# A change to a kernel

A Trainium2 kernel in raw Bass. Each change is traced through the code before it is run; then its result is given, and at the end why.

## The inputs

The reference program's inputs, by name, type and shape:

~~~text
x: float32 [4, 512, 512]
ctx_1024: float32 [4, 512, 256]
L0_xattn_in_proj_w: float32 [512, 256]
L0_xattn_conv_w: float32 [512, 1, 4]
L0_xattn_conv_b: float32 [512]
L0_xattn_x_proj_w: float32 [48, 512]
L0_xattn_dt_proj_w: float32 [512, 16]
L0_xattn_dt_proj_b: float32 [512]
L0_xattn_A_log: float32 [512, 16]
L0_xattn_D: float32 [512]
L0_ffn_gate_w: float32 [16, 512]
L0_ffn_sgate_w: float32 [1, 512]
L0_ffn_w13: float32 [16, 704, 512]
L0_ffn_w2: float32 [16, 512, 352]
L0_ffn_shared_gate_up_w: float32 [2816, 512]
L0_ffn_shared_down_w: float32 [512, 1408]
L1_xattn_in_proj_w: float32 [512, 256]
L1_xattn_conv_w: float32 [512, 4]
L1_xattn_conv_b: float32 [512]
L1_xattn_x_proj_w: float32 [48, 512]
L1_xattn_dt_proj_w: float32 [512, 16]
L1_xattn_dt_proj_b: float32 [512]
L1_xattn_A_log: float32 [512, 16]
L1_xattn_D: float32 [512]
L1_ffn_w_gate: float32 [2048, 512]
L1_ffn_w_up: float32 [2048, 512]
L1_ffn_w_down: float32 [512, 2048]
~~~

## The kernel

This version passes the check below. Parts that the changes do not touch are left out, as marked.

~~~python
import concourse.bass as bass
from concourse import mybir
from contextlib import ExitStack
F32 = mybir.dt.float32
F16 = mybir.dt.float16
BF16 = mybir.dt.bfloat16
I32 = mybir.dt.int32
U32 = mybir.dt.uint32
ALU = mybir.AluOpType
ACT = mybir.ActivationFunctionType
AX = mybir.AxisListType
ds = bass.ds
P = 128
B, L, H = 4, 512, 512
T = B * L
TT = T // P
DM = 256
DI, NS, DC, DR = 512, 16, 4, 16
KC = DI // P
HC = KC // 2
HK = H // P
E, TOPK, IE = 16, 4, 352
# ... lines 23 to 33 left out
R = 4
# ... lines 35 to 38 left out
STEPS = 2 * NS
# ... lines 40 to 42 left out
class Mem:
    def __init__(self, nc, ctx, tag):
        self.nc, self.ctx, self.tag, self.sems = nc, ctx, tag, []
    def sb(self, name, shape, dt=F32):
        return self.ctx.enter_context(self.nc.sbuf_tensor(f"{self.tag}_{name}", shape, dt))
    def ps(self, name, shape, dt=F32):
        return self.ctx.enter_context(self.nc.psum_tensor(f"{self.tag}_{name}", shape, dt))
    def sem(self, name):
        self.sems.append(self.ctx.enter_context(self.nc.semaphore(f"{self.tag}_{name}")))
        return self.sems[-1]
    def clear(self):
        with self.nc.Block() as block:
            @block.sync
            def _(sp):
# ... lines 57 to 65 stand in the diff
        self.w_x = m.sb("w_x", [P, KC, 96 + DR])
        self.w_up = m.sb("w_up", [P, DI])
        self.cw = m.sb("cw", [P, KC, DC])
        self.cb = m.sb("cb", [P, KC])
        self.db = m.sb("db", [P, KC])
        self.alog = m.sb("alog", [P, KC, NS])
        self.A = m.sb("A", [P, KC, NS])
        self.Dv = m.sb("Dv", [P, KC])
        self.ident = m.sb("ident", [P, P])
        self.U = m.sb("U", [P, dbl, KC, L])
        self.dlt = m.sb("dlt", [P, dbl, KC, L])
# ... lines 77 to 83 stand in the diff
        if alone:
            self.diagD = m.sb("diagD", [P, KC, P])
            self.pair = m.sb("pair", [P, 2, HC, L])
        if not alone:
            self.acc = self.hs[:, 0:2, :, :].rearrange("p a b t -> p (a b) t")
            self.tmp = self.hs[:, 2:4, :, :].rearrange("p a b t -> p (a b) t")
# ... lines 90 to 99 stand in the diff
        self.a_neg = m.sem("a_neg")
        self.diag_rdy = m.sem("diag_rdy")
        self.in_rdy = m.sem("in_rdy")
# ... lines 103 to 109 left out
        self.ar_rdy = m.sem("ar_rdy")
        self.e_rdy = m.sem("e_rdy")
        self.t_rdy = m.sem("t_rdy")
# ... lines 113 to 120 stand in the diff
        self.prod_done = m.sem("prod_done")
        self.acc_done = m.sem("acc_done")
        self.pair_done = m.sem("pair_done")
        self.sum_done = m.sem("sum_done")
        self.y_init = m.sem("y_init")
        self.y_out = m.sem("y_out")
        self.y_dram = m.sem("y_dram")
    def load(self, sp):
        d, l = self.d, self.l
        for dst, src in [(self.ident[:], d["ident"]), (self.sel[:], d["sel"]),
# ... lines 131 to 137 left out
    def load_ctx(self, sp, b):
        if b:
            sp.wait_ge(self.in_rdy, KC * b)
        sp.dma_start(self.cx[:], self.d["ctxT"].rearrange("(k p) n -> p k n", p=P)[:, :, b * L:(b + 1) * L])\
          .then_inc(self.cx_in, 16)
    def store_y(self, sp, y_ssm, b):
        if self.alone:
            sp.wait_ge(self.y_out, 2 * b + 2)
        else:
            sp.wait_ge(self.acc_done, (b + 1) * STEPS + R)
        sp.dma_start(y_ssm[b * L:(b + 1) * L, :].rearrange("(k p) n -> p k n", p=P),
                     self.U[:, b % self.dbl, :, :]).then_inc(self.y_dram, 16)
    def pe_start(self, pe):
        if self.alone:
            pe.sem_inc(self.sum_done, 1)
        pe.wait_ge(self.loaded, 160)
    def pe_in(self, pe, b, c):
        nc, g = self.nc, b * KC + c
        pe.wait_ge(self.cx_in, 16 * (b + 1))
        if c >= 2:
            pe.wait_ge(self.conv_v, 3 * (g - 1))
# ... lines 159 to 165 stand in the diff
        mm.then_inc(self.in_rdy, 1)
    def pe_x(self, pe, b):
        pe.wait_ge(self.u_rdy, b + 1)
        for c in range(KC):
            mm = self.nc.tensor.matmul(self.pw[0][0:96 + DR, :], self.w_x[:, c, :], self.U[:, b % self.dbl, c, :],
                                       start=(c == 0), stop=(c == KC - 1))
        mm.then_inc(self.xp_rdy, 1)
    def pe_dt(self, pe, b, c):
        pe.wait_ge(self.dts_rdy, b + 1)
        if c == 1:
            pe.wait_ge(self.bc_split, 5 * (b + 1))
        if c >= 2:
# ... lines 178 to 202 stand in the diff
        nc = self.nc
        act.wait_ge(self.loaded, 160)
# ... lines 205 to 211 stand in the diff
        act.wait_ge(self.in_rdy, b * KC + c + 1)
        if b:
            act.wait_ge(self.d_step, 3 * b)
            if not self.alone:
                act.wait_ge(self.acc_done, b * STEPS + R)
        self.nc.scalar.activation(self.acc[:, c, :], self.pw[c % 2][:], ACT.Identity,
                                  bias=self.cb[:, c:c + 1], scale=self.cw[:, c, DC - 1:DC]).then_inc(self.conv_a, 1)
    def act_u(self, act, b):
        act.wait_ge(self.conv_v, 3 * KC * (b + 1))
        if b >= self.dbl:
            act.wait_ge(self.y_dram, 16 * (b - self.dbl + 1))
        self.nc.scalar.activation(self.U[:, b % self.dbl, :, :], self.acc, ACT.Silu).then_inc(self.u_rdy, 1)
    def act_dt(self, act, b):
        act.wait_ge(self.xp_rdy, b + 1)
        self.nc.scalar.copy(self.low[96:96 + DR, :], self.pw[0][96:96 + DR, :]).then_inc(self.dts_rdy, 1)
    def act_z(self, act, b, c):
# ... lines 228 to 230 left out
        nc.scalar.activation(self.acc[:, c, :], self.pw[(c + 1) % 2][:], ACT.Abs, bias=self.db[:, c:c + 1])
        nc.scalar.activation(self.dlt[:, b % self.dbl, c, :], self.pw[(c + 1) % 2][:], ACT.Relu,
                             bias=self.db[:, c:c + 1]).then_inc(self.ar_rdy, 1)
    def act_e(self, act, b):
        act.wait_ge(self.ar_rdy, (b + 1) * KC)
        self.nc.scalar.activation(self.acc, self.acc, ACT.Exp, scale=-1.0).then_inc(self.e_rdy, 1)
# ... lines 237 to 249 stand in the diff
            ex = nc.scalar.activation(self.dA[:, q, k, 1:L], self.dlt[:, b % self.dbl, c, 1:L], ACT.Exp,
                                      scale=self.A[:, c, ds(n, 1)])
        ex.then_inc(self.exp_rdy, 1)
# ... lines 253 to 259 stand in the diff
        dve.wait_ge(self.loaded, 160)
        for c in range(KC if self.alone else 0):
# ... lines 262 to 268 stand in the diff
        dve.wait_ge(self.conv_a, g + 1)
        for t in range(1, DC):
            if t > 1:
                dve.wait_ge(self.conv_v, 3 * g + t - 1)
            self.nc.vector.scalar_tensor_tensor(
                out=acc[:, c, t:L], in0=self.pw[c % 2][:, 0:L - t], scalar=cw[:, c, DC - 1 - t:DC - t],
                in1=acc[:, c, t:L], op0=ALU.mult, op1=ALU.add).then_inc(self.conv_v, 1)
    def dve_split(self, dve, b):
        V, q, part, rest, ps = self.nc.vector, 5 * b, self.bc3[:, b % self.dbl, :], self.low[64:96, :], self.pw[0]
        dve.wait_ge(self.xp_rdy, b + 1)
        V.tensor_copy(part, ps[0:96, :]).then_inc(self.bc_split, 1)
        dve.wait_ge(self.bc_split, q + 1)
        V.tensor_tensor(rest, ps[64:96, :], part[64:96, :], ALU.subtract).then_inc(self.bc_split, 1)
        V.tensor_tensor(part[32:64, :], ps[32:64, :], part[32:64, :], ALU.subtract).then_inc(self.bc_split, 1)
# ... lines 283 to 292 left out
    def dve_delta(self, dve, b):
        V, D_ = self.nc.vector, self.dlt[:, b % self.dbl, :, :]
        dve.wait_ge(self.q_rdy, b + 1)
        V.tensor_tensor(D_, D_, self.acc, ALU.add).then_inc(self.d_step, 1)
        dve.wait_ge(self.d_step, 3 * b + 1)
        dve.wait_ge(self.ln_rdy, b + 1)
        V.tensor_tensor(D_, D_, self.tmp, ALU.add).then_inc(self.d_step, 1)
        dve.wait_ge(self.d_step, 3 * b + 2)
        V.tensor_tensor(self.du[:, b % self.dbl, :, :], D_, self.U[:, b % self.dbl, :, :], ALU.mult)\
# ... lines 302 to 318 stand in the diff
        if self.alone:
            pool.sem_inc(self.pair_done, 2)
        else:
            pool.sem_inc(self.acc_done, R)
    def pool_pair(self, pool, p, j):
        pool.wait_ge(self.prod_done, 2 * p + 2 + R)
        if not isinstance(p, int) or p:
            pool.wait_ge(self.sum_done, p)
        self.nc.gpsimd.tensor_tensor(self.pair[:, j // 2, :, :], self.hs[:, j, :, :], self.hs[:, j + 1, :, :],
                                     ALU.add).then_inc(self.pair_done, 1)
    def pool_y_init(self, pool, b):
        U = self.U[:, b % self.dbl, :, :]
        pool.wait_ge(self.d_step, 3 * (b + 1))
        self.nc.gpsimd.tensor_tensor(U, U, self.Dv[:].unsqueeze(2).to_broadcast([P, KC, L]), ALU.mult)\
            .then_inc(self.y_init, 1)
        pool.wait_ge(self.y_init, b + 1)
    def pool_add(self, pool, b, half, s, j):
        Y = self.U[:, b % self.dbl, half * HC:(half + 1) * HC, :]
        pool.wait_ge(self.prod_done, s + 1 + R)
        pool.wait_ge(self.acc_done, s + R)
# ... lines 339 to 352 stand in the diff
        whi = m.sb("whi", [P, 2, CW], F16)
        wlo = m.sb("wlo", [P, 2, CW], F16)
# ... lines 355 to 360 left out
        with nc.Block() as block:
            @block.sync
            def _(sp):
                S.load(sp)
                S.load_ctx(sp, 0)
                def w_load(k, i):
                    sp.dma_start(wst[:, k, :], d["w_all"][:, ds(i * (2 * CW) + k * CW, CW)]).then_inc(w_in[k], 16)
                def w_store(k, i, n):
                    sp.wait_ge(lo_rdy, n)
                    sp.dma_start(d["w_hi"][:, ds(i * (2 * CW) + k * CW, CW)], whi[:, k, :]).then_inc(w_out[k], 16)
                    sp.dma_start(d["w_lo"][:, ds(i * (2 * CW) + k * CW, CW)], wlo[:, k, :]).then_inc(w_out[k], 16)
# ... lines 372 to 383 left out
                sp.wait_ge(S.y_dram, 16 * B)
            @block.tensor
            def _(pe):
                S.pe_start(pe)
                def prologue(b, at):
                    if at == 0 or at == 3:
                        for c in range(2):
                            S.pe_in(pe, b, c + (2 if at else 0))
                    if at == 7:
                        S.pe_x(pe, b)
                    if at == 9 or at == 11:
                        for c in range(2):
                            S.pe_dt(pe, b, c + (2 if at == 11 else 0))
# ... lines 397 to 422 stand in the diff
                for b in range(B):
# ... lines 424 to 430 stand in the diff
                def prologue(b, at):
                    for c in range(2):
                        if at == 1 or at == 4:
                            S.act_conv(act, b, c + (2 if at == 4 else 0))
                        if at == 4 and c == 1 and b + 1 < B:
                            S.load_ctx(act, b + 1)
                        if at == 10 or at == 12:
                            S.act_z(act, b, c + (2 if at == 12 else 0))
                    if at == 6:
                        S.act_u(act, b)
                    if at == 8:
                        S.act_dt(act, b)
                    if at == 12:
                        S.act_e(act, b)
                    if at == 14:
                        S.act_ln(act, b)
                def hi(k, i):
                    act.wait_ge(w_in[k], 16 * i + 16)
                    if not isinstance(i, int) or i:
                        act.wait_ge(w_out[k], 32 * i)
                    nc.scalar.activation(whi[:, k, :], wst[:, k, :], ACT.Copy, scale=WS).then_inc(hi_rdy, 1)
                def scan(b, half):
# ... lines 453 to 459 stand in the diff
                                S.store_y(act, y_ssm, b - 1)
                        if n % 2 == 0:
                            hi(n // 2, s0 // R)
                        if b + 1 < B:
# ... lines 464 to 470 stand in the diff
                                prologue(b + 1, n + R)
# ... lines 472 to 478 stand in the diff
                    prologue(0, at)
                for b in range(B):
                    scan(b, 0)
                    scan(b, 1)
                S.act_y(act, B - 1, 1)
                S.store_y(act, y_ssm, B - 1)
            @block.vector
            def _(dve):
                S.dve_start(dve)
                def prologue(b, at):
                    if at == 2 or at == 5:
                        for c in range(2):
                            S.dve_conv(dve, b, c + (2 if at == 5 else 0))
                    if at == 8:
                        S.dve_split(dve, b)
                    if at == 13:
                        S.dve_t(dve, b)
                    if at == 15:
                        S.dve_delta(dve, b)
                def lo(k, i):
                    dve.wait_ge(hi_rdy, 2 * i + (k + 1))
                    if not isinstance(i, int) or i:
                        dve.wait_ge(w_out[k], 32 * i)
                    nc.vector.scalar_tensor_tensor(out=wlo[:, k, :], in0=wst[:, k, :], scalar=WS, in1=whi[:, k, :],
                                                   op0=ALU.mult, op1=ALU.subtract).then_inc(lo_rdy, 1)
                def scan(b, half):
                    s0, p0 = b * STEPS + half * NS, (b * STEPS + half * NS) // 2
                    dve.wait_ge(S.d_step, 3 * (b + 1))
                    for n in range(R):
                        S.dve_step(dve, b, half, s0 + n, p0 + n // 2, n)
                        if n % 2:
                            lo(n // 2, s0 // R)
                        if b + 1 < B:
                            prologue(b + 1, n + R * half)
                    if half:
                        for n in range(R, NS):
                            S.dve_step(dve, b, half, s0 + n, p0 + n // 2, n % R)
                            if n % 2:
                                lo(n % R // 2, (s0 + n) // R)
                            if b + 1 < B:
                                prologue(b + 1, n + R)
# ... lines 520 to 543 left out
def gate(nc, l, d, X, y_ssm, r):
    with ExitStack() as ctx:
        m = Mem(nc, ctx, f"gate{l}")
        ident = m.sb("ident", [P, P])
# ... lines 548 to 562 left out
        y_in = [m.sem(f"y_in{i}") for i in range(B)]
# ... lines 564 to 579 left out
        with nc.Block() as block:
            @block.sync
            def _(sp):
                sp.dma_start(ident[:], d["ident"]).then_inc(loaded, 16)
# ... lines 584 to 592 left out
            def _(dve):
# ... lines 594 to 602 left out
                nc.vector.scalar_tensor_tensor(out=nmr[:, 0, :], in0=mv[:, :, 0], scalar=-1.0, in1=rstd[:, 0, :],
                                               op0=ALU.mult, op1=ALU.mult).then_inc(ln_rdy, 1)
# ... lines 605 to 618 left out
                def layernorm(b):
# ... lines 620 to 623 left out
                    nc.vector.scalar_tensor_tensor(out=nmr[:, 1, own], in0=r["mv"][:, own, 0], scalar=-1.0,
                                                   in1=rstd[:, 1, own], op0=ALU.mult, op1=ALU.mult).then_inc(ln_rdy, 1)
                    dve.wait_ge(ln_rdy, b + 2)
                    for c in range(KC):
# ... lines 628 to 631 left out
                        nc.vector.tensor_scalar(xn[:, i % 4, :], X[:, i, :], rstd[:, 1, i:i + 1], nmr[:, 1, i:i + 1],
                                                ALU.mult, ALU.add).then_inc(xn_rdy, 1)
# ... lines 634 to 641 left out
            def _(act):
# ... lines 643 to 656 left out
                def evac(b):
                    for c in range(KC):
# ... lines 659 to 662 left out
                        nc.scalar.copy(xT[:, i % 4, :, :], pn[i % 2][:]).then_inc(xT_rdy, 1)
                if l == 0:
# ... lines 665 to 671 left out
                    nc.scalar.copy(r["logit"][:], plog[:, :, 0:E + 1]).then_inc(lg_out, 1)
            @block.gpsimd
            def _(pool):
                for i in range(TT):
                    pool.wait_ge(y_in[i // KC], 16)
                    pool.wait_ge(g_rdy, i + 1)
                    nc.gpsimd.tensor_tensor(Y[:, i, :], Y[:, i, :], G[:, i, :], ALU.mult).then_inc(yg_rdy, 1)
            @block.tensor
            def _(pe):
# ... lines 681 to 690 left out
                def router(b):
# ... lines 692 to 699 left out
                    for t in range(KC):
                        i = b * KC + t
                        pe.wait_ge(xT_rdy, i + 1)
                        for k in range(HK):
                            mm = nc.tensor.matmul(plog[:, i, 0:E + 1], xT[:, i % 4, k, :], wr[:, k, :],
                                                  start=(k == 0), stop=(k == HK - 1))
                        mm.then_inc(lg_rdy, 1)
# ... lines 707 to 714 left out
def routing(nc, d, r):
    with ExitStack() as ctx:
# ... lines 717 to 762 left out
        with nc.Block() as block:
# ... lines 764 to 776 left out
            def _(dve):
# ... lines 778 to 786 left out
                V.tensor_tensor(ex[:], logit, mx[:].unsqueeze(2).to_broadcast([P, TT, E]), ALU.subtract).then_inc(mx_rdy, 1)
# ... lines 788 to 820 left out
                for k in range(TOPK):
                    q = V.tensor_tensor(oh[:, k, :, :], oh[:, k, :, :], base[:], ALU.mult)
# ... lines 823 to 832 left out
                for g in range(TT * TOPK):
# ... lines 834 to 837 left out
                    V.tensor_scalar(ohs[:, g % 4, :], col[:, 0:NSTEP], stf[:, i, k:k + 1], tok[:, i:i + 1],
                                    ALU.is_equal, ALU.mult).then_inc(oh_rdy, 1)
                own(V.tensor_tensor(scm[:], start[0:1, :].unsqueeze(1).to_broadcast([1, NSTEP, E]),
                                    col[0:1, 0:NSTEP].unsqueeze(2).to_broadcast([1, NSTEP, E]), ALU.is_le))
# ... lines 842 to 844 left out
                own(V.tensor_tensor(scm[:], scm[:], turn[:].unsqueeze(1).to_broadcast([1, NSTEP, E]), ALU.mult))
# ... lines 846 to 861 left out
                    nc.tensor.matmul(pi[:], ohp[:, g % 4, :], ohs[:, g % 4, :], start=(g == 0),
                                     stop=(g == G - 1)).then_inc(oh_used, 1)
# ... lines 864 to 870 stand in the diff
        xg = m.sb("xg", [P, 2, H])
        ist = m.sb("ist", [P, 2], U32)
# ... lines 873 to 880 left out
        px = m.ps("px", [P, HK, P])
        ph = m.ps("ph", [P, 3, P])
        pg = m.ps("pg", [P, IE])
        pu = m.ps("pu", [P, IE])
        py = m.ps("py", [P, H])
# ... lines 886 to 905 left out
        PRO = 4
        PER = PRO + STEPS
        assert B * PER == NALL
        def halves(eng, one, b, h):
            g0, s0 = b * PER + PRO + h * NS, b * STEPS + h * NS
            change = g0 + R - 2 < NA <= g0 + NS - 3
# ... lines 912 to 919 left out
        with nc.Block() as block:
            @block.sync
            def _(sp):
                S.load(sp)
                S.load_ctx(sp, 0)
                for n in range(NEX):
                    e = E + n if n < NSH else n - NSH
                    if n >= WR:
                        f = sp.value_load(r["first"][0:1, n - WR + 1:n - WR + 2], min_val=1, max_val=NALL)
                        sp.wait_ge(y_rdy, f)
                        sp.sem_inc(w_free, 1)
# ... lines 931 to 935 left out
                    sp.sem_inc(w_rdy, 1)
                sp.wait_ge(S.y_dram, 16 * B)
            @block.gpsimd
            def _(pool):
                S.pool_start(pool)
                def fetch(g, j):
                    nc.gpsimd.tensor_copy(ist[:, j:j + 1], r["idx"][:, ds(g, 1)]).then_inc(ix_rdy, 1)
                    pool.wait_ge(ix_rdy, g + 1)
                    pool.sem_inc(ix_seen, 1)
# ... lines 945 to 952 left out
                for b in range(B):
                    def one(half, g, g2, s, p, n, j, routed):
# ... lines 955 to 958 left out
                        if not (isinstance(n, int) and s == b * STEPS):
                            last = 0 if isinstance(n, int) and n == 0 else half
# ... lines 961 to 972 left out
            def _(pe):
# ... lines 974 to 984 left out
                def down(g):
# ... lines 986 to 989 left out
                    for q, (_, n) in enumerate(ICH):
                        for z, (ht, W) in enumerate(((hth, Wh), (hth, Wl), (htl, Wh))):
                            mm = nc.tensor.matmul(py[:], ht[0:n, q, :], w_of(W, w, n, o + q * H, H),
                                                  start=(q == 0 and z == 0), stop=(q == 2 and z == 2))
                    mm.then_inc(y_rdy, 1)
# ... lines 995 to 1001 left out
                def up(g):
                    w = slot_of(g)
                    n = pe.value_load(r["tab"][0:1, 0, ds(g, 1)], min_val=1, max_val=NEX)
                    pe.wait_ge(xl_rdy, g + 1)
                    pe.wait_ge(w_rdy, n)
                    for k in range(HK):
                        for xt, W, z in ((xth, Wh, 0), (xth, Wl, 1), (xtl, Wh, 2)):
                            for ps, o in ((pg, 0), (pu, IE)):
                                mm = nc.tensor.matmul(ps[:], xt[:, k, :], w_of(W, w, P, k * 2 * IE + o, IE),
                                                      start=(k == 0 and z == 0), stop=(k == HK - 1 and z == 2))
                    mm.then_inc(gu_rdy, 1)
                def down_before(g):
                    if not isinstance(g, int) or g >= 2:
                        down(g - 2)
                def second(g):
                    if not isinstance(g, int) or g >= 1:
# ... lines 1018 to 1020 left out
                for b in range(B):
# ... lines 1022 to 1038 left out
                            S.pe_dt(pe, b, 2)
                            S.pe_dt(pe, b, 3)
                    def one(h, g, g2, s, p, n, j, routed):
# ... lines 1042 to 1050 stand in the diff
                h_transpose(NALL - 1)
                down(NALL - 1)
            @block.scalar
            def _(act):
# ... lines 1055 to 1057 left out
                def h_hi(g):
                    act.wait_ge(th_rdy, g + 1)
                    nc.scalar.copy(hth[:, 0:2, :], ph[:, 0:2, :])
                    nc.scalar.copy(hth[0:96, 2, :], ph[0:96, 2, :]).then_inc(hth_rdy, 1)
# ... lines 1062 to 1064 left out
                def y_store(g, j):
                    act.wait_ge(py_read, g + 1)
                    act.dma_start(r["y_d"][ds(g * P - NA * P, P), :], yo[:, j, :]).then_inc(y_st[j], 16)
                def late(g, j, routed):
                    if not isinstance(g, int) or g >= 1:
# ... lines 1070 to 1074 left out
                for b in range(B):
                    for at in range(PRO):
# ... lines 1077 to 1083 left out
                        if at == 1:
                            S.act_conv(act, b, 2)
                            S.act_conv(act, b, 3)
                            if b + 1 < B:
# ... lines 1088 to 1099 left out
                            S.act_e(act, b)
                            S.act_ln(act, b)
                    def one(h, g, g2, s, p, n, j, routed):
# ... lines 1103 to 1110 stand in the diff
                for j in range(2):
                    y_store(NALL - 2 + j, j)
                S.store_y(act, y_ssm, B - 1)
# ... lines 1114 to 1116 left out
            def _(dve):
                def x_lo(g):
                    dve.wait_ge(xh_rdy, g + 1)
                    nc.vector.scalar_tensor_tensor(out=xtl[:], in0=px[:], scalar=XS, in1=xth[:],
                                                   op0=ALU.mult, op1=ALU.subtract).then_inc(xl_rdy, 1)
# ... lines 1122 to 1126 left out
                def silu_up(g):
                    dve.wait_ge(sg_rdy, g + 1)
                    nc.vector.scalar_tensor_tensor(out=sg[:], in0=sg[:], scalar=1.0, in1=pg[:],
                                                   op0=ALU.add, op1=ALU.mult).then_inc(gt_rdy, 1)
                    dve.wait_ge(gt_rdy, g + 1)
                    nc.vector.scalar_tensor_tensor(out=hh[:], in0=pu[:], scalar=0.5 * HS / (XS * WS) ** 2, in1=sg[:],
                                                   op0=ALU.mult, op1=ALU.mult).then_inc(hh_rdy, 1)
                def y(g, g2, j, routed):
                    if not routed:
                        t = dve.value_load(r["tab"][0:1, 2, ds(g, 1)], min_val=0, max_val=TT - 1)
                    dve.wait_ge(y_rdy, g + 1)
                    if routed:
                        if not isinstance(g, int) or g >= NA + 2:
                            dve.wait_ge(y_st[j], 16 * g2 - 16 * (NA // 2))
                        nc.vector.tensor_scalar(yo[:, j, :], py[:], 1.0 / (HS * WS), None, ALU.mult).then_inc(py_read, 1)
                        return
                    if not isinstance(g, int) or g:
                        dve.wait_ge(py_read, g)
                    xs = X[:, ds(t, 1), :].rearrange("p o n -> p (o n)")
                    nc.vector.scalar_tensor_tensor(out=xs, in0=py[:], scalar=sigs[:, ds(t, 1)], in1=xs,
                                                   op0=ALU.mult, op1=ALU.add).then_inc(py_read, 1)
                def y_before(g, g2, j, routed):
                    if not isinstance(g, int) or g >= 2:
                        y(g - 2, g2 - 1, j, routed)
                nc.vector.tensor_scalar(sigs[:], r["sig"][:], 1.0 / (HS * WS), None, ALU.mult).then_inc(sg_scl, 1)
                S.dve_start(dve)
                dve.wait_ge(sg_scl, 1)
                for b in range(B):
                    for at in range(PRO):
# ... lines 1156 to 1168 left out
                            S.dve_split(dve, b)
                        if at == 3:
                            S.dve_t(dve, b)
# ... lines 1172 to 1177 stand in the diff
                        silu_up(g)
                    halves(dve, one, b, 0)
                    halves(dve, one, b, 1)
# ... lines 1181 to 1186 left out
def combine(nc, d, r, X, Wq, wsc):
    with ExitStack() as ctx:
# ... lines 1189 to 1192 left out
        W = m.sb("W", [P, NP, IF])
# ... lines 1194 to 1198 left out
        pa = m.ps("pa", [P, 4])
# ... lines 1200 to 1213 left out
        with nc.Block() as block:
# ... lines 1215 to 1249 left out
            def _(dve):
# ... lines 1251 to 1260 left out
                def scales():
                    dve.wait_ge(all_rdy, 1)
                    V.tensor_scalar(wsc[:], pa[:, 0:3], 1.0 / (H * IF), EPS, ALU.mult, ALU.add).then_inc(sc_rdy, 1)
# ... lines 1264 to 1268 left out
                for g in range(TT * TOPK):
# ... lines 1270 to 1273 left out
                    V.scalar_tensor_tensor(out=X[:, i, :], in0=yr[:, g % NR, :], scalar=r["w8"][:, i, k:k + 1],
                                           in1=X[:, i, :], op0=ALU.mult, op1=ALU.add).then_inc(used, 1)
# ... lines 1276 to 1284 left out
def quant_ffn(nc, d, r, X, Wq, wsc, out):
    with ExitStack() as ctx:
        m = Mem(nc, ctx, "ffn")
        ident = m.sb("ident", [P, P], BF16)
# ... lines 1289 to 1331 left out
        with nc.Block() as block:
            @block.sync
            def _(sp):
                sp.dma_start(ident[:], d["ident_bf"]).then_inc(loaded, 16)
# ... lines 1336 to 1340 left out
            def _(dve):
# ... lines 1342 to 1351 left out
                V.scalar_tensor_tensor(out=nmr[:], in0=mv[:, :, 0], scalar=-1.0, in1=rstd[:], op0=ALU.mult,
                                       op1=ALU.mult).then_inc(ln_rdy, 1)
# ... lines 1354 to 1361 left out
                def add(i):
                    dve.wait_ge(dn_rdy, i + 1)
                    V.scalar_tensor_tensor(out=X[:, i, :], in0=pd[:], scalar=sh[:, i, 3:4], in1=X[:, i, :],
                                           op0=ALU.mult, op1=ALU.add).then_inc(x_rdy, 1)
                x_scale(0)
                x_scale(1)
                for i in range(TT):
                    dve.wait_ge(xs_rdy, i + 1)
                    for f in range(FC):
                        g, own_f = i * FC + f, gg[:, i % 2, f * 512:(f + 1) * 512]
                        dve.wait_ge(sg_rdy, g + 1)
                        V.scalar_tensor_tensor(out=own_f, in0=pu[g % 2][:], scalar=sx[:, i, 4:5], in1=own_f,
                                               op0=ALU.mult, op1=ALU.mult).then_inc(gh_rdy, 1)
# ... lines 1375 to 1396 left out
            def _(act):
# ... lines 1398 to 1410 left out
                def x_evac(i):
                    act.wait_ge(tx_rdy, i + 1)
                    nc.scalar.copy(xqT[:, i % 2, :, :], pt[0][:, 0:HK, :]).then_inc(xqT_rdy, 1)
                def h_evac(i, a):
                    act.wait_ge(th_rdy, 2 * i + a + 1)
                    nc.scalar.copy(hqT[:, i % 2, 8 * a:8 * a + 8, :], pt[a][:]).then_inc(hqT_rdy, 1)
# ... lines 1417 to 1452 left out
            def _(pe):
# ... lines 1454 to 1471 left out
                def down(i):
                    if i:
                        pe.wait_ge(x_rdy, i)
                    for k in range(FK):
                        if k % 8 == 0:
                            pe.wait_ge(hqT_rdy, 2 * i + k // 8 + 1)
                        mm = nc.tensor.matmul(pd[:], hqT[:, i % 2, k, :], Wq[2][:, k // 4, (k % 4) * H:(k % 4 + 1) * H],
                                              start=(k == 0), stop=(k == FK - 1))
                    mm.then_inc(dn_rdy, 1)
                x_transpose(0)
                for i in range(TT):
                    pe.wait_ge(xqT_rdy, i + 1)
                    for f in range(FC):
# ... lines 1485 to 1487 left out
                        for ps, w in ((pg, 0), (pu, 1)):
                            for k in range(HK):
                                mm = nc.tensor.matmul(ps[g % 2][:], xqT[:, i % 2, k, :], Wq[w][:, k, f * 512:(f + 1) * 512],
                                                      start=(k == 0), stop=(k == HK - 1))
                        mm.then_inc(gu_rdy, 1)
# ... lines 1493 to 1596 left out
~~~

## The check

Each version is built for the chip and then run in the instruction-level simulator with its race detector on. The run must end, and the outputs must be finite and agree with the reference within bounds. A version can fail by a data race, a semaphore race, a deadlock, NaN or inf, wrong values, a read of memory that it has not written, or a refusal by the build. The simulator fills memory that was never written with NaN and refuses most reads of bytes that still belong to an earlier tile.

## Change 1, to the kernel above

~~~diff
--- before.py
+++ after.py
@@ -57,9 +57,9 @@
                 for s in self.sems:
                     sp.sem_clear(s)
 class Ssm:
-    def __init__(self, nc, m, l, d, dbl, nb, ny, ring, alone):
-        self.alone, self.ny = alone, ny
-        self.nc, self.l, self.d, self.dbl, self.nb, self.ring = nc, l, d, dbl, nb, ring
+    def __init__(self, nc, m, l, d, dbl, ring, alone):
+        self.alone = alone
+        self.nc, self.l, self.d, self.dbl, self.ring = nc, l, d, dbl, ring
         self.sel = m.sb("sel", [96, 2 * NS, P], BF16)
         self.cx = m.sb("cx", [P, 2, L])
         self.w_in = m.sb("w_in", [P, 2, DI])
@@ -77,7 +77,6 @@
         self.du = m.sb("du", [P, dbl, KC, L])
         self.bc3 = m.sb("bc3", [96, dbl, L], BF16)
         self.low = m.sb("low", [P, L])
-        self.Bs = m.sb("Bs", [P, ring, L])
         self.Cs = m.sb("Cs", [P, R, L])
         self.dA = m.sb("dA", [P, ring, HC, L])
         self.hs = m.sb("hs", [P, R, HC, L])
@@ -90,10 +89,11 @@
         else:
             self.acc = m.sb("acc", [P, KC, L])[:]
             self.tmp = m.sb("tmp", [P, KC, L])[:]
-        self.pB = [m.ps(f"pB{i}", [P, L]) for i in range(nb)]
-        self.pC = [m.ps(f"pC{i}", [P, L]) for i in range(nb)]
-        self.pY = [[m.ps(f"pY{i}{k}", [P, L]) for k in range(HC)] for i in range(ny)]
-        self.pw = [m.ps(f"pw{i}", [P, L]) for i in range(2)] if alone else [self.pB[0], self.pC[0]]
+        self.bu = m.ps("bu", [P, HC, L])
+        self.pB = m.ps("pB", [P, L])
+        self.pC = m.ps("pC", [P, L]) if alone else self.pB
+        self.pY = [m.ps(f"pY{k}", [P, L]) for k in range(HC)] if alone else None
+        self.pw = [m.ps(f"pw{i}", [P, L]) for i in range(2)] if alone else [self.bu[:, k, :] for k in range(2)]
         self.loaded = m.sem("loaded")
         self.cx_in = m.sem("cx_in")
         self.a_exp = m.sem("a_exp")
@@ -113,8 +113,9 @@
         self.q_rdy = m.sem("q_rdy")
         self.ln_rdy = m.sem("ln_rdy")
         self.d_step = m.sem("d_step")
-        self.bc_rdy = m.sem("bc_rdy")
-        self.bc_evac = m.sem("bc_evac")
+        self.b_rdy = m.sem("b_rdy")
+        self.c_rdy = m.sem("c_rdy")
+        self.c_evac = m.sem("c_evac")
         self.exp_rdy = m.sem("exp_rdy")
         self.bu_done = m.sem("bu_done")
         self.scan_done = m.sem("scan_done")
@@ -159,7 +160,7 @@
         elif b:
             pe.wait_ge(self.ar_rdy, b * KC)
             if not self.alone:
-                pe.wait_ge(self.bc_evac, b * STEPS + self.nb)
+                pe.wait_ge(self.scan_done, b * STEPS + self.ring)
         for k in range(2):
             mm = nc.tensor.matmul(self.pw[c % 2][:], self.w_in[:, k, c * P:(c + 1) * P], self.cx[:, k, :],
                                   start=(k == 0), stop=(k == 1))
@@ -178,25 +179,31 @@
             pe.wait_ge(self.ar_rdy, b * KC + c - 1)
         self.nc.tensor.matmul(self.pw[(c + 1) % 2][:], self.w_up[96:96 + DR, c * P:(c + 1) * P],
                               self.low[96:96 + DR, :], start=True, stop=True).then_inc(self.dtz_rdy, 1)
-    def pe_spread(self, pe, b, s, n, j):
-        nc = self.nc
-        pe.wait_ge(self.bc_evac, s + 1)
-        nc.tensor.matmul(self.pB[j % self.nb][:], self.sel[:, ds(n, 1), :], self.bc3[:, b % self.dbl, :],
-                         start=True, stop=True)
-        nc.tensor.matmul(self.pC[j % self.nb][:], self.sel[:, ds(n + NS, 1), :], self.bc3[:, b % self.dbl, :],
-                         start=True, stop=True).then_inc(self.bc_rdy, 1)
+    def pe_spread_b(self, pe, b, s, n):
+        pe.wait_ge(self.bu_done, s + 1)
+        if not self.alone:
+            pe.wait_ge(self.c_evac, s + 1)
+        self.nc.tensor.matmul(self.pB[:], self.sel[:, ds(n, 1), :], self.bc3[:, b % self.dbl, :],
+                              start=True, stop=True).then_inc(self.b_rdy, 1)
+    def pe_spread_c(self, pe, b, s, n):
+        if self.alone:
+            pe.wait_ge(self.c_evac, s + 1)
+        else:
+            pe.wait_ge(self.bu_done, s + 2)
+        self.nc.tensor.matmul(self.pC[:], self.sel[:, ds(n + NS, 1), :], self.bc3[:, b % self.dbl, :],
+                              start=True, stop=True).then_inc(self.c_rdy, 1)
     def pe_y_init(self, pe, b, half):
-        if 2 * b + half - self.ny >= 0:
-            pe.wait_ge(self.y_out, 2 * b + half + 1 - self.ny)
+        if 2 * b + half > 0:
+            pe.wait_ge(self.y_out, 2 * b + half)
         for k in range(HC):
-            mm = self.nc.tensor.matmul(self.pY[half % self.ny][k][:], self.diagD[:, half * HC + k, :],
+            mm = self.nc.tensor.matmul(self.pY[k][:], self.diagD[:, half * HC + k, :],
                                        self.U[:, b % self.dbl, half * HC + k, :],
                                        start=True, stop=False, skip_group_check=True)
         mm.then_inc(self.y_init, 1)
-    def pe_sum(self, pe, half, p, par, last=False):
+    def pe_sum(self, pe, p, par, last=False):
         pe.wait_ge(self.pair_done, p + 3)
         for k in range(HC):
-            mm = self.nc.tensor.matmul(self.pY[half % self.ny][k][:], self.ident[:], self.pair[:, par, k, :],
+            mm = self.nc.tensor.matmul(self.pY[k][:], self.ident[:], self.pair[:, par, k, :],
                                        start=False, stop=last, skip_group_check=True)
         mm.then_inc(self.sum_done, 1)
     def act_start(self, act):
@@ -205,7 +212,7 @@
         nc.scalar.activation(self.alog[:], self.alog[:], ACT.Exp).then_inc(self.a_exp, 1)
         act.wait_ge(self.a_exp, 1)
         nc.scalar.activation(self.A[:], self.alog[:], ACT.Copy, scale=-1.0).then_inc(self.a_neg, 1)
-        act.sem_inc(self.bc_evac, self.nb)
+        act.sem_inc(self.c_evac, 1)
         act.wait_ge(self.a_neg, 1)
         act.wait_ge(self.diag_rdy, KC + 1 if self.alone else 1)
     def act_conv(self, act, b, c):
@@ -237,13 +244,12 @@
     def act_ln(self, act, b):
         act.wait_ge(self.q_rdy, b + 1)
         self.nc.scalar.activation(self.tmp, self.tmp, ACT.Ln, bias=1.0).then_inc(self.ln_rdy, 1)
-    def act_step(self, act, b, half, s, n, j):
+    def act_c(self, act, s, j):
+        act.wait_ge(self.c_rdy, s + 1)
+        act.wait_ge(self.prod_done, s + 1)
+        self.nc.scalar.copy(self.Cs[:, j, :], self.pC[:]).then_inc(self.c_evac, 1)
+    def act_exp(self, act, b, half, s, n, j):
         nc, q = self.nc, j % self.ring
-        act.wait_ge(self.bc_rdy, s + 1)
-        act.wait_ge(self.bu_done, s + 1)
-        nc.scalar.copy(self.Bs[:, q, :], self.pB[j % self.nb][:])
-        act.wait_ge(self.prod_done, s + 1)
-        nc.scalar.copy(self.Cs[:, j, :], self.pC[j % self.nb][:]).then_inc(self.bc_evac, 1)
         act.wait_ge(self.scan_done, s + 1)
         for k in range(HC):
             c = half * HC + k
@@ -253,7 +259,7 @@
     def act_y(self, act, b, half):
         act.wait_ge(self.sum_done, (2 * b + half + 1) * NS // 2 + 1)
         for k in range(HC):
-            cp = self.nc.scalar.copy(self.U[:, b % self.dbl, half * HC + k, :], self.pY[half % self.ny][k][:])
+            cp = self.nc.scalar.copy(self.U[:, b % self.dbl, half * HC + k, :], self.pY[k][:])
         cp.then_inc(self.y_out, 1)
     def dve_start(self, dve):
         nc = self.nc
@@ -262,7 +268,7 @@
             nc.vector.tensor_scalar(self.diagD[:, c, :], self.ident[:], self.Dv[:, c:c + 1], None,
                                     ALU.mult).then_inc(self.diag_rdy, 1)
         nc.vector.memset(self.dA[:, :, :, 0:1], 0.0).then_inc(self.diag_rdy, 1)
-        dve.sem_inc(self.bu_done, self.ring)
+        dve.sem_inc(self.bu_done, 1)
         dve.sem_inc(self.scan_done, self.ring)
     def dve_conv(self, dve, b, c):
         g, acc, cw = b * KC + c, self.acc, self.cw
@@ -302,17 +308,19 @@
          .then_inc(self.d_step, 1)
     def dve_step(self, dve, b, half, s, p, j):
         nc, q = self.nc, j % self.ring
-        dve.wait_ge(self.bc_evac, s + 1 + self.nb)
+        dve.wait_ge(self.b_rdy, s + 1)
+        dve.wait_ge(self.scan_done, s + self.ring)
+        nc.vector.tensor_tensor(self.bu[:], self.du[:, b % self.dbl, half * HC:(half + 1) * HC, :],
+                                self.pB[:].unsqueeze(1).to_broadcast([P, HC, L]), ALU.mult).then_inc(self.bu_done, 1)
         if self.alone:
             dve.wait_ge(self.pair_done, p + 1)
         else:
             dve.wait_ge(self.acc_done, s + 1)
-        nc.vector.tensor_tensor(self.hs[:, j, :, :], self.du[:, b % self.dbl, half * HC:(half + 1) * HC, :],
-                                self.Bs[:, q:q + 1, :].to_broadcast([P, HC, L]), ALU.mult).then_inc(self.bu_done, 1)
         dve.wait_ge(self.exp_rdy, s + 1)
-        dve.wait_ge(self.bu_done, s + 1 + self.ring)
-        flat = self.hs[:, j, :, :].rearrange("p k t -> p (k t)")
-        nc.vector.tensor_tensor_scan(flat, self.dA[:, q, :, :].rearrange("p k t -> p (k t)"), flat,
+        dve.wait_ge(self.bu_done, s + 2)
+        nc.vector.tensor_tensor_scan(self.hs[:, j, :, :].rearrange("p k t -> p (k t)"),
+                                     self.dA[:, q, :, :].rearrange("p k t -> p (k t)"),
+                                     self.bu[:].rearrange("p k t -> p (k t)"),
                                      0.0, ALU.mult, ALU.add).then_inc(self.scan_done, 1)
     def pool_start(self, pool):
         pool.sem_inc(self.prod_done, R)
@@ -339,14 +347,14 @@
         self.nc.gpsimd.tensor_tensor(Y, Y, self.hs[:, j, :, :], ALU.add).then_inc(self.acc_done, 1)
     def pool_step(self, pool, s, j):
         pool.wait_ge(self.scan_done, s + 1 + self.ring)
-        pool.wait_ge(self.bc_evac, s + 1 + self.nb)
+        pool.wait_ge(self.c_evac, s + 2)
         self.nc.gpsimd.tensor_tensor(self.hs[:, j, :, :], self.hs[:, j, :, :],
                                      self.Cs[:, j:j + 1, :].to_broadcast([P, HC, L]), ALU.mult)\
             .then_inc(self.prod_done, 1)
 def ssm_first(nc, d, X, y_ssm):
     with ExitStack() as ctx:
         m = Mem(nc, ctx, "ssm0")
-        S = Ssm(nc, m, 0, d, dbl=2, nb=1, ny=2, ring=R, alone=True)
+        S = Ssm(nc, m, 0, d, dbl=2, ring=R, alone=True)
         NCH = 2 * B * STEPS // R
         CW = NEX * WE // NCH
         wst = m.sb("wst", [P, 2, CW])
@@ -397,26 +405,31 @@
                 def scan(b, half):
                     s0, p0 = b * STEPS + half * NS, (b * STEPS + half * NS) // 2
                     pe.wait_ge(S.bc_split, 5 * (b + 1))
+                    for n in range(R):
+                        S.pe_spread_b(pe, b, s0 + n, n)
+                        S.pe_spread_c(pe, b, s0 + n, n)
+                        if (b or half) and n % 2:
+                            S.pe_sum(pe, p0 + n // 2 - 2, n // 2, last=(n == 3))
+                        if n < R - 1 and b + 1 < B:
+                            prologue(b + 1, n + R * half)
                     S.pe_y_init(pe, b, half)
-                    for n in range(R):
-                        S.pe_spread(pe, b, s0 + n, n, n)
-                        if (b or half) and n % 2:
-                            S.pe_sum(pe, 1 - half, p0 + n // 2 - 2, n // 2, last=(n == 3))
-                        if b + 1 < B:
-                            prologue(b + 1, n + R * half)
+                    if b + 1 < B:
+                        prologue(b + 1, R - 1 + R * half)
                     if half:
                         for n in range(R, NS):
-                            S.pe_spread(pe, b, s0 + n, n, n % R)
+                            S.pe_spread_b(pe, b, s0 + n, n)
+                            S.pe_spread_c(pe, b, s0 + n, n)
                             if n % 2:
-                                S.pe_sum(pe, half, p0 + n // 2 - 2, n // 2 % 2)
+                                S.pe_sum(pe, p0 + n // 2 - 2, n // 2 % 2)
                             if b + 1 < B:
                                 prologue(b + 1, n + R)
                         return
                     with pe.Fori(1, NS // R) as i:
                         for j in range(R):
-                            S.pe_spread(pe, b, R * i + (s0 + j), R * i + j, j)
+                            S.pe_spread_b(pe, b, R * i + (s0 + j), R * i + j)
+                            S.pe_spread_c(pe, b, R * i + (s0 + j), R * i + j)
                             if j % 2:
-                                S.pe_sum(pe, half, (R // 2) * i + (p0 + j // 2 - 2), j // 2)
+                                S.pe_sum(pe, (R // 2) * i + (p0 + j // 2 - 2), j // 2)
                 for at in range(AT):
                     prologue(0, at)
                 pe.wait_ge(S.diag_rdy, KC + 1)
@@ -424,7 +437,7 @@
                     scan(b, 0)
                     scan(b, 1)
                 for p in range(2):
-                    S.pe_sum(pe, 1, B * STEPS // 2 - 2 + p, p, last=(p == 1))
+                    S.pe_sum(pe, B * STEPS // 2 - 2 + p, p, last=(p == 1))
             @block.scalar
             def _(act):
                 S.act_start(act)
@@ -453,7 +466,8 @@
                     s0 = b * STEPS + half * NS
                     act.wait_ge(S.d_step, 3 * (b + 1))
                     for n in range(R):
-                        S.act_step(act, b, half, s0 + n, n, n)
+                        S.act_c(act, s0 + n, n)
+                        S.act_exp(act, b, half, s0 + n, n, n)
                         if n == R - 1 and (b or half):
                             S.act_y(act, b - 1 + half, 1 - half)
                             if not half:
@@ -464,7 +478,8 @@
                             prologue(b + 1, n + R * half)
                     if half:
                         for n in range(R, NS):
-                            S.act_step(act, b, half, s0 + n, n, n % R)
+                            S.act_c(act, s0 + n, n % R)
+                            S.act_exp(act, b, half, s0 + n, n, n % R)
                             if n % 2 == 0:
                                 hi(n % R // 2, (s0 + n) // R)
                             if b + 1 < B:
@@ -472,7 +487,8 @@
                         return
                     with act.Fori(1, NS // R) as i:
                         for j in range(R):
-                            S.act_step(act, b, half, R * i + (s0 + j), R * i + j, j)
+                            S.act_c(act, R * i + (s0 + j), j)
+                            S.act_exp(act, b, half, R * i + (s0 + j), R * i + j, j)
                             if j % 2 == 0:
                                 hi(j // 2, i + s0 // R)
                 for at in range(AT):
@@ -864,7 +880,7 @@
 def experts_and_ssm(nc, d, r, X, y_ssm):
     with ExitStack() as ctx:
         m = Mem(nc, ctx, "moe")
-        S = Ssm(nc, m, 1, d, dbl=1, nb=1, ny=0, ring=2, alone=False)
+        S = Ssm(nc, m, 1, d, dbl=1, ring=2, alone=False)
         ident = S.ident
         Wh = m.sb("Wh", [P, WR, WE], F16)
         Wl = m.sb("Wl", [P, WR, WE], F16)
@@ -1042,9 +1058,10 @@
                         x_transpose(g, g2, j % 2)
                         if isinstance(n, int) and s == b * STEPS:
                             pe.wait_ge(S.ar_rdy, (b + 1) * KC)
-                        S.pe_spread(pe, b, s, n, j)
+                        S.pe_spread_b(pe, b, s, n)
                         down_before(g)
                         second(g)
+                        S.pe_spread_c(pe, b, s, n)
                     for h in range(2):
                         halves(pe, one, b, h)
                 down(NALL - 2)
@@ -1103,8 +1120,9 @@
                         x_hi(g)
                         if isinstance(n, int) and s == b * STEPS:
                             act.wait_ge(S.d_step, 3 * (b + 1))
-                        S.act_step(act, b, h, s, n, j)
+                        S.act_exp(act, b, h, s, n, j)
                         late(g, j % 2, routed)
+                        S.act_c(act, s, j)
                     halves(act, one, b, 0)
                     halves(act, one, b, 1)
                 h_hi(NALL - 1)
@@ -1172,6 +1190,8 @@
                             S.dve_delta(dve, b)
                     def one(half, g, g2, s, p, n, j, routed):
                         x_lo(g)
+                        if isinstance(n, int) and s == b * STEPS:
+                            dve.wait_ge(S.d_step, 3 * (b + 1))
                         S.dve_step(dve, b, half, s, p, j)
                         y_before(g, g2, j % 2, routed)
                         h_lo(g - 1)
~~~

### Trace

1. The diff in order:
 - `Ssm.__init__` loses `nb` and `ny`; SBUF `Bs` goes.
 - PSUM: new `bu` [P,2,512], single `pB`, `pC` (an alias of `pB` when not alone), two `pY`; `pw` is an own pair, or the two halves of `bu`.
 - Semaphores `b_rdy`, `c_rdy`, `c_evac` replace `bc_rdy`, `bc_evac`.
 - `pe_in` waits on `scan_done`; `pe_spread` splits; `pe_y_init` and `pe_sum` use one `pY` set.
 - `act_step` splits into `act_c` and `act_exp`; start credits become 1.
 - `dve_step` writes `bu` in PSUM and scans from it into `hs`; `pool_step` waits on `c_evac`.
 - `ssm_first`: PE order changes, with `pe_y_init` after n=3.
 - `experts_and_ssm`: spread C goes to the end of PE's step, `act_c` to the end of ACT's; DVE gains a `d_step` wait.

2. PSUM space. Alone: bu 2 + pB 1 + pC 1 + pY 2 + pw 2 = 8 banks. Not alone: bu 2 + pB 1, then px, ph, pg, pu, py one each = 8. Each fits the 8 banks of the Trainium skill's "PSUM — Partial Sum Buffer". `bu` is the first PSUM tensor of `Ssm`, so its two 2 KiB halves fall on bank boundaries if the allocation starts at one. SBUF shrinks by `Bs`.

3. Operands. The multiply takes `du` (SBUF) and `pB` (PSUM), output fp32 in PSUM; the scan takes `dA` (SBUF) and `bu` (PSUM), output SBUF. The same skill page permits one PSUM tensor input on VectorE and 4-byte writes. Shapes: `pB` broadcasts to [P,2,512]; the flattened scan has 1024 elements against 1024, and column 0 of each `dA` row is the memset zero. `pw` entries as APs are indexed in the same manner as `acc`, another AP.

4. Are `pB` and `pC` overwritten early when alone? `bu_done` starts at 1. `pe_spread_b(s)` waits `s + 1`: s=0 needs 1 (credit), s=5 needs 6, meaning multiplies 0..4 done. `pe_spread_c(s)` waits `c_evac` s+1: copies 0..s-1 done. `act_c` waits `c_rdy` s+1. Last s=127: 128 on each. Closed.

5. Not alone the two share a bank. spread_b(s): `bu_done` s+1 and `c_evac` s+1, so both earlier readers are done. DVE reads on `b_rdy` s+1. spread_c(s) waits `bu_done` s+2, so multiply s has finished. ACT reads on `c_rdy` s+1. Writer and readers alternate strictly; no bank conflict.

6. `bu` has one slot. Multiply s waits `scan_done >= s + ring`: credit ring plus s scans, so scan s-1 has finished reading. Scan s waits `bu_done >= s + 2`, so multiply s has landed. These waits matter, because the skill's "VectorE: DVE Perf Modes" says the pipeline drain does not make same-engine read-after-write safe. Both directions are waited.

7. `hs`, `dA`, `Cs`. Scan s now is the only writer of `hs[j]`; `pair_done >= p + 1` with credit 2 means pair p-2 done; otherwise `acc_done >= s + 1` with credit 4 means add s-4 done. `act_exp` waits `scan_done` s+1: scan s-ring done. `act_c` waits `prod_done` s+1: product s-4 done. `pool_step` waits `c_evac` s+2: copy s done. All but the last hold at s=0 by credit, the last needs copy 0, and all hold at s=127.

8. Does the MoE prologue collide with `bu` as `pw`? At block b≥1, `pe_in` for c<2 waits `scan_done` b*32+2, every scan of earlier blocks done. In the other direction, the first multiply of a block writes both banks while ACT could still read `pw` in `act_z`. The added `dve.wait_ge(S.d_step, 3 * (b + 1))` rests on `dve_delta`, which waits `ln_rdy`; `act_e` waits `ar_rdy` (b+1)*KC, and that is incremented by the last `pw` reads. The e-to-q link is in left-out lines, but PE also waits `ar_rdy` (b+1)*KC before spread_b of the block, and the multiply waits `b_rdy`. Closed twice.

9. Aliases `acc`/`tmp` on `hs`: the first scan of a block comes after the full `d_step` count, so their last reader, the add of `tmp`, is done. `act_conv` of the next block keeps `acc_done` b*32+4. `bc3` with one slot: `dve_split` waits `xp_rdy`, posted by a matmul issued after the last spread_c, and matmuls complete in program order ("TensorE: Matmul & The Clock Gate").

10. Single `pY`. For b=0, half=1 (s0=16, p0=8): n=1 sums pair 6, n=3 sums pair 7 with `last`, then `pe_y_init` waits `y_out` 1. ACT at n=3 runs `act_y(0,0)`, waiting `sum_done` 9 = credit 1 + 8 sums. PE issued those before blocking, so no cycle. n=5 sums p0+2-2=8, after the new start. In the loop i=1, j=1: 2+8+0-2 form gives the same index. Final two sums are 62, 63 and `act_y(3,1)` waits 65 = 1+64. `U` for half 1 is read by y_init before `act_y(b,1)` writes it.

11. Can PE's block at y_init starve ACT before n=3? ACT needs `c_rdy` of s0..s0+3 (issued), scan s0-1, product s0-1, and prologue items at 0..2, or in half 1 at 4..6 (PE's part at 0, or in half 1 at 3, is issued). `hi` at n=2 depends on the previous round's DVE work. Prologue at=3 or 7 comes after y_init; DVE consumes them at 5 and 8, so nothing loops. `pool_pair` p0 needs sum p0-2, issued at n=1; scan s0+4 needs pair p0. Tight but acyclic. PE spread_b(s) needs multiply s-1, hence scan s-2, hence pair two behind.

12. MoE order. DVE step s needs spread_b(s) and exp(s), both ahead of the late work. PE's down(g-2) needs h_lo(g-2) from DVE's prior trip; up(g) needs x_lo(g), which precedes `dve_step`. spread_c(s) needs multiply s, which needs spread_b(s), scan s-1, the x_lo(g) ahead of it and, at a block's first step, the full `d_step` count. `act_c(s)` comes after `late(g)`, whose visible inputs (up, y) do not need product s; scan s needs only add s-4. The Pool order is partly left out; the printed waits form no cycle.

13. Semaphore credits: each of `bu_done`, `c_evac`, `scan_done` is raised by one engine, and its credit comes before all of that engine's compute increments of it, so here no wait can be met by a different increment.

14. The riskiest new access is DVE's write over `bu` where it doubles as `pw`; PE's `ar_rdy` wait with `b_rdy`, and the added `d_step` wait, close it. No fault stands; the remaining doubt is in unseen MoE lines. The forecast is a pass.

Verdict before the run: it passes the check (chance of passing: 85 in 100).

### Result

The version passed the check. It also gave the right result on a Trainium2 chip.

## Why change 1 passed

A near version failed with a data race:

~~~text
RaceCondition: Single-core race (core 0)
WRITE(ssm0_bu) without proper synchronization with prior op READ(ssm0_bu) which is DVE instruction #29, but this WRITE is only synchronized with DVE instructions through #28.
Prior Instruction I-2390 : DVE TensorScalarPtr wait:S[ssm0_bu_done]>=2 out=[dt.float32@ssm0_hs_set:[[4096, 128], [1, 1024]]] in=[dt.float32@ssm0_dA_set:[[4096, 128], [1, 1024]], 0, dt.float32@ssm0_bu_set:[[1024, 128], [1, 1024]]] op0=AluOpType.mult reverse0=False op1=AluOpType.add reverse1=False apply_transpose=False is_tensor_scalar_addr=False is_scalar_tensor_tensor=True is_tensor_tensor_scan=True negate_second_output=False  update:S[ssm0_scan_done]++1
[cut]
~~~

From that version to this one:

~~~diff
--- before.py
+++ after.py
@@ -310,4 +310,5 @@
         nc, q = self.nc, j % self.ring
         dve.wait_ge(self.b_rdy, s + 1)
+        dve.wait_ge(self.scan_done, s + self.ring)
         nc.vector.tensor_tensor(self.bu[:], self.du[:, b % self.dbl, half * HC:(half + 1) * HC, :],
                                 self.pB[:].unsqueeze(1).to_broadcast([P, HC, L]), ALU.mult).then_inc(self.bu_done, 1)
@@ -1190,4 +1191,6 @@
                     def one(half, g, g2, s, p, n, j, routed):
                         x_lo(g)
+                        if isinstance(n, int) and s == b * STEPS:
+                            dve.wait_ge(S.d_step, 3 * (b + 1))
                         S.dve_step(dve, b, half, s, p, j)
                         y_before(g, g2, j % 2, routed)
~~~

The place where it could most easily have broken is `bu`, a single PSUM buffer that DVE's multiply overwrites every step while DVE's previous scan reads it. The line that keeps it right is `dve.wait_ge(self.scan_done, s + self.ring)`. For `ssm_first` `ring` is 4 and `dve_start` adds 4, so at s=1 the wait needs 5, which is the credit plus scan 0.

The near version lacks that line. Its multiply waits only on `b_rdy`. The PE matmul behind that count waits for `bu_done`, which counts multiplies, so nothing waited on has followed scan 0. The message fits: instruction I-2390, DVE #29, is the scan that reads `ssm0_bu` with `ssm0_bu_done`>=2 (s=0), and the unsynchronized write is then the multiply of s=1. The write was known to follow only #28.

The deciding rule comes from the message: a DVE write needs a wait or an explicit drain that covers an earlier DVE read of the same bytes. The skill page on VectorE states the hazard only for a read after a write, which is the case that `dve.wait_ge(self.bu_done, s + 2)` closes. For a write after a read on the chip it gives no measurement. The near version on a chip: not run.

The trace in hindsight. Step 6 decided it. It named the single slot and the `scan_done` wait, though its page reason, "read-after-write", covers only the `bu_done` wait.

Step 7 is false in "Scan s now is the only writer of `hs[j]`": `pool_step` also writes its product into `self.hs[:, j, :, :]`. The waits counted there still cover it.

Step 10 is false in "In the loop i=1, j=1: 2+8+0-2": p0=8 is half 1, which returns before the loop. For b=0 the loop has p0=0 and the first index is 2+0+0-2=0.

Steps 8 and 12 rested partly on left-out lines, the `act_e` to `q_rdy` link and the Pool order in `experts_and_ssm`. The pass in the simulator and the right result on the chip show no failure there.

To carry over. When a change moves a ring-buffered DVE operand into one buffer that DVE itself refills each step, check that the refill has a wait or an explicit drain that covers the last reader, since a count of earlier writes does not cover that read.
